# A change to a kernel

A Trainium2 kernel in raw Bass. Each change is traced through the code before it is run; then its result is given, and at the end why.

## The inputs

From the reference program:

~~~python
kernel_name = 'mk_seq_postln_d1_jaxref_r8_1719be'
_drawn_inputs = setup_inputs
def setup_inputs(seed: int=0):
    np.random.seed(seed)
    _w = jnp.asarray
    def _L0_attn_setup():
        import jax, jax.numpy as jnp
        import numpy as np
        import math
        N_HEADS = 16
        WINDOW_SIZE = 128
        DILATION = 4
        def _sparse_mask(S, window, dilation):
            i = jnp.arange(S)[:, None]
            j = jnp.arange(S)[None, :]
            win = (j <= i) & (j >= i - window + 1)
            base = i - window - dilation
            dil = (j <= base) & (jnp.mod(base - j, dilation) == 0)
            return win | dil
        key = jax.random.key(seed)
        k1, k2, k3 = jax.random.split(key, 3)
        B, S, D = (2, 256, 128)
        x = jax.random.normal(k1, (B, S, D), dtype=jnp.float32)
        qkv = 0.01 * jax.random.normal(k2, (3 * D, D), dtype=jnp.float32)
        wo = 0.01 * jax.random.normal(k3, (D, D), dtype=jnp.float32)
        return {'x': x, 'qkv': qkv, 'wo': wo}
    _L0_attn_in = _L0_attn_setup()
    def _L0_ffn_setup():
        import jax, jax.numpy as jnp
        import numpy as np
        NUM_EXPERTS = 8
        TOP_K = 2
        D = 128
        H = 4 * D
        B, S = (4, 256)
        key = jax.random.key(seed)
        ks = jax.random.split(key, 8)
        s = 0.02
        return {'x': jax.random.normal(ks[0], (B, S, D), dtype=jnp.float32), 'gate_w': jax.random.normal(ks[1], (NUM_EXPERTS, D), dtype=jnp.float32) * s, 'gate_b': jnp.zeros((NUM_EXPERTS,), dtype=jnp.float32), 'w1': jax.random.normal(ks[2], (NUM_EXPERTS, D, H), dtype=jnp.float32) * s, 'b1': jnp.zeros((NUM_EXPERTS, H), dtype=jnp.float32), 'w2': jax.random.normal(ks[3], (NUM_EXPERTS, H, D), dtype=jnp.float32) * s, 'b2': jnp.zeros((NUM_EXPERTS, D), dtype=jnp.float32)}
    _L0_ffn_in = _L0_ffn_setup()
    _d = {'L0_attn_x': _L0_attn_in['x'], 'L0_attn_qkv': _L0_attn_in['qkv'], 'L0_attn_wo': _L0_attn_in['wo'], 'L0_ffn_gate_w': _L0_ffn_in['gate_w'], 'L0_ffn_gate_b': _L0_ffn_in['gate_b'], 'L0_ffn_w1': _L0_ffn_in['w1'], 'L0_ffn_b1': _L0_ffn_in['b1'], 'L0_ffn_w2': _L0_ffn_in['w2'], 'L0_ffn_b2': _L0_ffn_in['b2']}
    _x0 = _d['L0_attn_x']
    _d['L0_attn_x'] = jax.random.normal(jax.random.fold_in(jax.random.key(seed), 1), (8, 512, 128), dtype=_x0.dtype)
    del _x0
    return _d
def setup_inputs(seed=0):
    import zlib
    import numpy as np
    out = dict(_drawn_inputs(seed))
    spreads = {'L0_ffn_gate_b': (0.0, 0.1), 'L0_ffn_b1': (0.0, 0.485), 'L0_ffn_b2': (0.0, 0.1)}
    factors = {'L0_attn_qkv': 8.0, 'L0_attn_wo': 8.0}
    for name, (base, spread) in spreads.items():
        noise = np.random.default_rng([zlib.crc32(name.encode()), seed]).standard_normal(out[name].shape)
        drawn = base * np.exp(spread * noise) if base else spread * noise
        out[name] = jnp.asarray(drawn.astype(out[name].dtype))
    for name, factor in factors.items():
        out[name] = (out[name] * factor).astype(out[name].dtype)
    return out
~~~

## The kernel

This version passes the check below. Parts that the changes do not touch are left out, as marked.

~~~python
from contextlib import ExitStack
import concourse.bass as bass
from concourse import mybir
FP32 = mybir.dt.float32
FP32R = mybir.dt.float32r
BF16 = mybir.dt.bfloat16
ALU = mybir.AluOpType
ACT = mybir.ActivationFunctionType
AX = mybir.AxisListType
B, S, D = 8, 512, 128
H, DH = 16, 8
P = 128
NB = S // P
TB = B * NB
WINDOW, DILATION = 128, 4
E, FH = 8, 512
NCH = FH // P
CH = E * NCH
EPS = 1e-5
SCALE = float(DH) ** -0.5
MASKED = -1e30
BELOW = -3e38
G = 4
# ... lines 24 to 29 stand in the diff
KEY_CHUNKS = [[(0, 0)], [(1, 0)], [(2, 0), (3, 256)]]
# ... lines 31 to 38 stand in the diff
BODY_LAST = sorted(MAXES[:3] + POST)
START = ["w0", "w1", "w2", "w3", "gw", "b1", "xT", "q", "k", "V", "m0"]
BASE_MID = len(START) + len(BODY_FIRST)
BASE_LAST = BASE_MID + len(BODY_MID) * (B - 2)
BASE_TAIL = BASE_LAST + len(BODY_LAST)
def is_at(b, n):
    return isinstance(b, int) and b == n
def body_steps(b):
    return BODY_FIRST if is_at(b, 0) else BODY_LAST if is_at(b, B - 1) else BODY_MID
def in_body(b, name):
    k = [n for _, n in body_steps(b)].index(name) + 1
    if is_at(b, 0):
        return len(START) + k
    if is_at(b, B - 1):
        return BASE_LAST + k
    return BASE_MID + len(BODY_MID) * (b - 1) + k
def side_of(name, b):
    if name in ("xT", "q", "k", "V", "m0"):
        return START.index(name) + 1 if is_at(b, 0) else in_body(b - 1, name)
    if name in ("m1", "m2", "m3"):
        return in_body(b, name)
    if is_at(b, B - 1):
# ... lines 61 to 67 stand in the diff
        return 3 * B if is_at(f, B - 1) else 2 + 2 + 3 * f + 1
    k = 1 if name == "wT" else 2
    if is_at(f, 0):
        return k
# ... lines 72 to 78 stand in the diff
            return ctx.enter_context(nc.sbuf_tensor(name, shape, dt))
        def pb(name):
            return ctx.enter_context(nc.psum_tensor(name, [P, S], FP32))
        def sem(name):
            return ctx.enter_context(nc.semaphore(name))
        QS = sb("QS", [P, 2, H, S], FP32R)
        KS = sb("KS", [P, 2, UNITS, S], FP32R)
        split = sb("split", [P, 4, S], FP32R)
        PR = sb("PR", [P, 2, G, PW])
        VA = sb("VA", [P, 2, NB, H, 2 * VW])
        yT_all = sb("yT_all", [P, B, S])
        logits = sb("logits", [P, TB, E])
        w_all = sb("w_all", [P, TB, 2, E], FP32R)
# ... lines 92 to 97 stand in the diff
        mask_q = sb("mask_q", [P, S], BF16)
        mask_k = sb("mask_k", [P, S], BF16)
        idf = sb("idf", [P, P])
        idb = sb("idb", [P, P], BF16)
        sel = sb("sel", [2 * E, E, P], FP32R)
# ... lines 103 to 109 stand in the diff
        b2s = sb("b2s", [2 * E, D])
        gbias = sb("gbias", [P, E])
        rank = sb("rank", [P, E])
        mx = sb("mx", [P, 2, NB, G])
        rec = sb("rec", [P, 2, NB, G, 2])
        stats = sb("stats", [P, NB, 6])
        mean_var = sb("mean_var", [P, NB, 2])
        var_eps = sb("var_eps", [P, NB])
        rstd = sb("rstd", [P, NB])
        minus_half = sb("minus_half", [P, NB])
        gs = sb("gs", [P, 8, TB])
        w_tok = sb("w_tok", [P, NB, 2, E])
        wT = sb("wT", [2 * E, 2, S], FP32R)
        m_row = wT[0:G, :, :]
        ST = [pb(f"ST{i}") for i in range(3)]
        SM = [pb(f"SM{i}") for i in range(2)]
        OP = [pb(f"OP{i}") for i in range(2)]
        SIDE = pb("SIDE")
# ... lines 128 to 134 stand in the diff
        cleared_dve, cleared_pool, idb_ready = sem("cleared_dve"), sem("cleared_pool"), sem("idb_ready")
# ... lines 136 to 142 stand in the diff
        h_filled, gelu_done, hhi_done, hlo_done = sem("h_filled"), sem("gelu_done"), sem("hhi_done"), sem("hlo_done")
        w2_done, wb_filled, wb_copied = sem("w2_done"), sem("wb_filled"), sem("wb_copied")
        scaled, added, ff_filled, ff_drained = sem("scaled"), sem("added"), sem("ff_filled"), sem("ff_drained")
        wtok_ready, ff_step, out_in = sem("wtok_ready"), sem("ff_step"), sem("out_in")
        sel_in, sel_ready = sem("sel_in"), sem("sel_ready")
        past_wait = sem("past_wait")
        var_ready, rstd_ready = sem("var_ready"), sem("rstd_ready")
        prf = PR[:, :, :, :].rearrange("p a g c -> p (a g c)")
        hf = [prf[:, S * i:S * (i + 1)] for i in range(4)]
        wb_sb = [prf[:, S * (4 + i):S * (5 + i)] for i in range(2)]
        part = [prf[:, S * (6 + i):S * (7 + i)] for i in range(2)]
        acc = [prf[:, S * (8 + i):S * (9 + i)] for i in range(2)]
        out_sb = [prf[:, S * (10 + i):S * (11 + i)] for i in range(2)]
        W2 = [prf[:, S * (12 + e):S * (13 + e)].rearrange("p (c d) -> p c d", c=NCH) for e in range(E)]
# ... lines 157 to 159 left out
        STACK_IN = 16 * 2 * G
# ... lines 161 to 169 left out
        def own_wait(eng):
            eng.sem_inc(past_wait, 1)
# ... lines 172 to 174 left out
        def _(sp):
            sp.dma_start(idf[:], ident[:, :]).then_inc(const_in, 16)
            for i in range(3):
                sp.dma_start(wrows[:, i, :], qkv[i * D:(i + 1) * D, :]).then_inc(const_in, 16)
            sp.dma_start(wrows[:, 3, :], wo[:, :]).then_inc(const_in, 16)
            sp.dma_start(grows[0:E, :], gate_w[:, :]).then_inc(const_in, 16)
            sp.dma_start(grows[32:64, :], b1.rearrange("e (c p) -> (e c) p", p=P)).then_inc(const_in, 16)
            sp.dma_start(x_in[:], x_v[0]).then_inc(x_loaded, 16)
            sp.dma_start(mask_q[:], maskq[:, :]).then_inc(mask_in, 16)
            sp.dma_start(mask_k[:], maskk[:, :]).then_inc(mask_in, 16)
            sp.dma_start(b2s[0:E, :], b2[:, :]).then_inc(mask_in, 16)
            sp.dma_start(b2s[E:2 * E, :], b2[:, :]).then_inc(mask_in, 16)
            sp.dma_start(gbias[:], gate_b.rearrange("(o e) -> o e", o=1).broadcast_to([P, E])).then_inc(mask_in, 16)
            sp.dma_start(select_in, select[:, :]).then_inc(sel_in, 16)
            sp.dma_start(y[:], x_v[0]).then_inc(xres_loaded, 16)
            def m_rows(b, p, s):
                sp.wait_ge(side_drained, side_of(f"m{s}", b))
                for g in range(G):
                    sp.dma_start(QS[32 * g + ROW_M:32 * g + ROW_M + 1, p, G * g + s, :].bitcast(FP32),
                                 m_row[g:g + 1, s % 2, :].bitcast(FP32)).then_inc(mrow_in, 16)
            def stacks(b, p):
                for j, name in enumerate("qk"):
                    sp.wait_ge(side_drained, side_of(name, b))
                    for t, lo in enumerate([(0, 0, 1), (0, 1, 0)][j]):
                        sp.dma_start(scratch[j, P * t:P * (t + 1)],
                                     split[:, 2 * j + lo, :].bitcast(FP32)).then_inc(scratch_in, 16)
# ... lines 201 to 213 stand in the diff
            sp.dma_start(x_in[:], x_v[1]).then_inc(x_loaded, 16)
            m_rows(0, 0, 0)
            sp.wait_ge(sel_ready, 1)
            sp.dma_start(W1[:], w1.rearrange("e d f -> d e f")).then_inc(w1_in, 16)
            def body(b, p):
                m_rows(b, p, 1)
                if not is_at(b, B - 1):
                    if not is_at(b, 0):
                        sp.wait_ge(st_filled, b * (SLOTS * NC3))
                        own_wait(nc.sync)
                        sp.wait_ge(stack_in, (b + 1) * STACK_IN)
                        own_wait(nc.sync)
                    else:
                        sp.wait_ge(stack_in, STACK_IN)
                    stacks(b + 1, 1 - p)
                m_rows(b, p, 2)
                m_rows(b, p, 3)
                if not is_at(b, 0):
                    sp.wait_ge(side_filled, side_of("yT", b - 1))
                    sp.dma_start(y[:], at_batch(x_v, b)).then_inc(xres_loaded, 16)
                if not is_at(b, B - 1):
                    sp.wait_ge(side_filled, side_of("xT", b + 1))
                    own_wait(nc.sync)
                    sp.dma_start(x_in[:], at_batch(x_v, (b + 2) % B)).then_inc(x_loaded, 16)
                    m_rows(b + 1, 1 - p, 0)
            batches(sp, body)
            sp.wait_ge(pv_done, B * UNITS)
            for e in range(E):
                sp.dma_start(W2[e], w2[e].rearrange("(c p) d -> p c d", p=P)).then_inc(w2_in[e], 16)
            def store(f, p):
                sp.wait_ge(ff_drained, ff_side_of("out", f))
                sp.dma_start(at_batch(out_v, f), out_sb[p].rearrange("p (k d) -> p k d", k=NB)).then_inc(out_in, 16)
            batches(sp, store)
            sp.wait_ge(out_in, 16 * (B + 1))
            sp.wait_ge(x_loaded, 16 * (B + 1))
            sp.wait_ge(scratch_in, B * SCRATCH_IN + 32)
        @block.gpsimd
        def _(pool):
            nc.gpsimd.sem_inc(kept, 1)
            nc.gpsimd.sem_inc(out_in, 16)
            nc.gpsimd.memset(KS[:, 1].bitcast(FP32), 0.0)
            nc.gpsimd.memset(VA[:], 0.0)
            nc.gpsimd.memset(minus_half[:], -0.5)
# ... lines 257 to 270 stand in the diff
                for k in range(NB):
# ... lines 272 to 280 stand in the diff
                if e == 0:
                    pool.wait_ge(ff_drained, ff_side_of("b2", f))
                else:
                    pool.wait_ge(added, f * E + e)
                nc.gpsimd.tensor_tensor(acc[p], acc[p], part[e % 2], ALU.add).then_inc(added, 1)
            def ff_body(f, p):
                for e in range(E):
                    add(f, p, e)
                    if e == 1 and not is_at(f, 0):
                        power(f - 1 + B)
            batches(pool, ff_body)
            power(B - 1 + B)
        @block.scalar
        def _(act):
            def copy_side(dst, src, name, b, scale=None):
                act.wait_ge(side_filled, side_of(name, b))
                if scale is None:
                    return nc.scalar.copy(dst, src)
# ... lines 299 to 307 stand in the diff
                    copy_side(split[:, 2 * "qk".index(name), :], SIDE[:], name, b).then_inc(hi_ready, 1)
                elif name == "V":
                    if is_at(b, 0):
                        act.wait_ge(cleared_pool, 1)
                        act.wait_ge(cleared_dve, 1)
                    elif not is_at(b, 1):
                        act.wait_ge(pv_done, (b - 1) * UNITS)
                    src = SIDE[:].rearrange("p (k h t d) -> p k h t d", k=NB, t=2, d=DH)
                    for t in range(2):
                        last = copy_side(VA[:, p, :, t::2, VW * t:VW * t + DH], src[:, :, :, t, :], name, b)
                    last.then_inc(side_drained, 1)
                elif name[0] == "m":
                    s = int(name[1])
                    u = b * UNITS + s
                    if not (isinstance(u, int) and u < 2):
                        act.wait_ge(mrow_in, (u - 1) * (16 * G))
                    copy_side(m_row[:, s % 2, :], SIDE[0:G, :], name, b, -1.0).then_inc(side_drained, 1)
                elif name == "AT":
                    if not is_at(b, 0):
                        act.wait_ge(kept, b + 1)
                    copy_side(T[:], SIDE[:], name, b).then_inc(side_drained, 1)
                elif name == "yT":
                    copy_side(T[:], SIDE[:], name, b).then_inc(side_drained, 1)
# ... lines 331 to 333 left out
            def copy_o(b, half):
                act.wait_ge(pv_done, b * UNITS + 2 * half + 2)
                if not is_at(b, 0):
                    act.wait_ge(side_filled, side_of("OA" if half == 0 else "OB", b - 1))
                nc.scalar.copy(O_sb[:, half, :], OP[half][:]).then_inc(o_copied, 1)
            for i in range(4):
                act.wait_ge(side_filled, i + 1)
                src = SIDE[:, 0:D]
                if i < 2:
                    src = src.rearrange("p (h d) -> p d h", h=H)
                    nc.scalar.copy(WT[:, i, :].rearrange("p (d h) -> p d h", h=H), src).then_inc(side_drained, 1)
                else:
                    nc.scalar.copy(WT[:, i, :], src).then_inc(side_drained, 1)
            act.wait_ge(side_filled, 5)
            nc.scalar.copy(gwT[:], SIDE[:, 0:E]).then_inc(side_drained, 1)
            act.wait_ge(side_filled, 6)
            nc.scalar.copy(b1T[:], SIDE[:, 0:CH]).then_inc(side_drained, 1)
            for name in START[6:]:
                evacuate(name, 0, 0)
            def body(b, p):
                for i in range(SLOTS):
                    s, g = divmod(i, G)
                    u = b * UNITS + s
                    if g == 0 and not (isinstance(u, int) and u < 2):
                        act.wait_ge(pv_done, u - 1)
                    for c in range(NC3):
                        act.wait_ge(st_filled, b * (SLOTS * NC3) + i * NC3 + c + 1)
                        n = CHUNK_AT[c + 1] - CHUNK_AT[c]
                        nc.scalar.activation(PR[:, s % 2, g, CHUNK_AT[c]:CHUNK_AT[c + 1]], ST[c][:, 0:n],
                                             ACT.Exp, scale=SCALE).then_inc(exp_done, 1)
                        if c == 1:
                            for name in [n for j, n in body_steps(b) if j == i]:
                                if name in ("xT", "q", "k", "V", "m0"):
                                    evacuate(name, b + 1, 1 - p)
                                elif name[0] == "m":
                                    evacuate(name, b, p)
                                else:
                                    evacuate(name, b - 1, 1 - p)
                    if i == 4 and not is_at(b, 0):
                        copy_o(b - 1, 1)
                    if i == 12:
                        copy_o(b, 0)
# ... lines 376 to 380 left out
            def copy_wT(f, p):
                act.wait_ge(ff_filled, ff_side_of("wT", f))
                nc.scalar.copy(wT[:, p, :], SIDE[0:2 * E, :]).then_inc(ff_drained, 1)
            def hidden_hi(f, m):
# ... lines 385 to 388 left out
                nc.scalar.copy(KS[:, 0, m % 4, :], hf[m % 4]).then_inc(hhi_done, 1)
            def ff_body(f, p):
                for m in range(CH):
# ... lines 392 to 399 left out
                        hidden_hi(f - 1, CH - 1)
                    if m % NCH == 1:
                        e = m // NCH
                        act.wait_ge(wb_filled, f * E + e + 1)
# ... lines 404 to 418 stand in the diff
            nc.vector.memset(OP[0][:], 0.0)
            nc.vector.memset(OP[1][:], 0.0)
            nc.vector.memset(QS[:, 0].bitcast(FP32), 0.0)
            dve.wait_ge(cleared_pool, 1)
# ... lines 423 to 427 left out
            nc.vector.tensor_copy(idb[:], idf[:]).then_inc(idb_ready, 1)
            def chain(sem_, before, per):
                k = [0]
                def step(ins):
                    k[0] += 1
                    ins.then_inc(sem_, 1)
                    dve.wait_ge(sem_, before + k[0])
                    assert k[0] <= per
                return step
            def low_part(name, b):
                j = "qk".index(name)
                dve.wait_ge(hi_ready, b * 2 + j + 1)
                nc.vector.tensor_tensor(split[:, 2 * j + 1, :], SIDE[:], split[:, 2 * j, :].bitcast(FP32),
                                        ALU.subtract).then_inc(side_drained, 1)
            def maxima(b, p, s, g, c):
                u = b * UNITS + s
                if g + c == 0 and not (isinstance(u, int) and u < 2):
                    s2 = (s + 2) % UNITS
                    dve.wait_ge(side_filled, side_of(f"m{s2}", b if s >= 2 else b - 1))
                n = b * (SLOTS * NC3) + (G * s + g) * NC3 + c
                dve.wait_ge(smax_filled, n + 1)
                own_wait(nc.vector)
                for qb, at in QUERY_CHUNKS[c]:
                    w = (qb + 1) * P
                    sm = SM[(g + c) % 2][:, at:at + w]
                    last = nc.vector.tensor_tensor_reduce(
# ... lines 454 to 475 stand in the diff
                    half = "OA OB".split().index(name)
                    step = chain(norm_step, b * 2 + half, 1)
                    o = SIDE[:].rearrange("p (k g w) -> p k g w", k=NB, g=G)
                    step(nc.vector.reciprocal(rec[:, half], o[:, :, :, DH:2 * VW:VW]))
                    a = att[:].rearrange("p k (g s d) -> p k g s d", g=G, s=UNITS)
                    for t in range(2):
                        last = nc.vector.tensor_tensor(
                            a[:, :, :, 2 * half + t, :], o[:, :, :, VW * t:VW * t + DH],
                            rec[:, half, :, :, t].unsqueeze(3).broadcast_to([P, NB, G, DH]), ALU.mult)
                    last.then_inc(side_drained, 1)
                elif name == "proj":
                    step = chain(ln_step, b * 2, 2)
                    dve.wait_ge(xres_loaded, (b + 1) * 16)
# ... lines 489 to 495 stand in the diff
                        gbias[:, :].unsqueeze(1).broadcast_to([P, NB, E]), ALU.add).then_inc(side_drained, 1)
            def gate():
                step = chain(gate_step, 0, 20)
                V = nc.vector
                gt = [prf[:, S * 4 + TB * E * i:S * 4 + TB * E * (i + 1)].rearrange("p (k e) -> p k e", e=E) for i in range(5)]
                wide = lambda a: a.unsqueeze(2).broadcast_to([P, TB, E])
                ranks = rank[:, :].unsqueeze(1).broadcast_to([P, TB, E])
                dve.wait_ge(side_drained, side_of("gate", B - 1))
                dve.wait_ge(pv_done, B * UNITS)
                step(V.tensor_reduce(gs[:, 0, :], logits[:], AX.X, ALU.max))
                step(V.tensor_tensor(gt[0], logits[:], wide(gs[:, 0, :]), ALU.is_equal))
                step(V.tensor_tensor(gt[1], gt[0], ranks, ALU.mult))
                step(V.tensor_reduce(gs[:, 1, :], gt[1], AX.X, ALU.max))
                step(V.tensor_tensor(gt[2], gt[1], wide(gs[:, 1, :]), ALU.is_equal))
                step(V.tensor_scalar_mul(gt[1], gt[2], BELOW))
                step(V.tensor_tensor(gt[0], gt[1], logits[:], ALU.add))
                step(V.tensor_reduce(gs[:, 2, :], gt[0], AX.X, ALU.max))
                V.tensor_tensor(gs[:, 4, :], gs[:, 2, :], gs[:, 0, :], ALU.subtract).then_inc(gdiff_ready, 1)
                step(V.tensor_tensor(gt[1], gt[0], wide(gs[:, 2, :]), ALU.is_equal))
# ... lines 515 to 533 left out
            def body(b, p):
                for i in range(SLOTS):
                    s, g = divmod(i, G)
                    for c in range(NC3):
                        if not (is_at(b, B - 1) and s >= 2):
                            maxima(*unit_of(b, p, s + 2), g, c)
                        if c == 1:
                            for name in [n for j, n in body_steps(b) if j == i]:
                                if name in ("q", "k"):
                                    low_part(name, b + 1)
                                elif name in ("OA", "OB", "proj", "gate"):
                                    post(name, b - 1)
# ... lines 546 to 548 left out
            def take_w(f):
                dve.wait_ge(kept, f + 2)
# ... lines 551 to 554 left out
            def split_y(f, p):
                nc.vector.tensor_copy(split[:, 2 * p, :], yT_of(f)).then_inc(y_split, 1)
                dve.wait_ge(y_split, f * 2 + 1)
                nc.vector.tensor_tensor(split[:, 2 * p + 1, :], yT_of(f), split[:, 2 * p, :].bitcast(FP32),
                                        ALU.subtract).then_inc(y_split, 1)
            def start_sum(f, p):
                dve.wait_ge(ff_filled, ff_side_of("b2", f))
                nc.vector.tensor_tensor(acc[p], SIDE[:], yT_of(f), ALU.add).then_inc(ff_drained, 1)
            def split_w(e):
# ... lines 564 to 566 left out
                for j, w, done in ((0, W1[:, e, :], w1_split), (1, prf[:, S * (12 + e):S * (13 + e)], w2_split)):
                    nc.vector.tensor_copy(QS[:, j, 2 * e, :], w).then_inc(done, 1)
                    dve.wait_ge(done, 2 * e + 1)
                    nc.vector.tensor_tensor(QS[:, j, 2 * e + 1, :], w, QS[:, j, 2 * e, :].bitcast(FP32),
                                            ALU.subtract).then_inc(done, 1)
            def weigh(f, e):
                dve.wait_ge(w2_done, f * CH + (e + 1) * NCH)
                dve.wait_ge(wb_copied, f * E + e + 1)
# ... lines 575 to 586 stand in the diff
                    if is_at(f, 0) and m % NCH == 0 and m // NCH + 1 < E:
                        split_w(m // NCH + 1)
                    dve.wait_ge(hhi_done, n + 1)
                    nc.vector.tensor_tensor(KS[:, 1, m % 4, :], hf[m % 4], KS[:, 0, m % 4, :].bitcast(FP32),
                                            ALU.subtract).then_inc(hlo_done, 1)
                    if m % NCH == 3:
                        e = m // NCH - 1
                        if e >= 0:
# ... lines 595 to 609 stand in the diff
            split_y(0, 0)
            split_w(0)
# ... lines 612 to 618 stand in the diff
            def side(name, b):
                pe.wait_ge(side_drained, side_of(name, b) - 1)
            def blocks(k):
                return slice(k * P, (k + 1) * P)
            def side_step(name, b):
                side(name, b)
                if name == "xT":
                    pe.wait_ge(x_loaded, (b + 1) * 16)
# ... lines 627 to 636 stand in the diff
                    for k in range(NB):
                        last = nc.tensor.transpose(SIDE[0:G, blocks(k)], mx[:, s % 2, k, :], idf[:])
                elif name in ("OA", "OB"):
                    half = "OA OB".split().index(name)
                    pe.wait_ge(o_copied, b * 2 + half + 1)
                    for k in range(NB):
                        last = nc.tensor.transpose(SIDE[:, blocks(k)], O_sb[:, half, blocks(k)], idf[:])
                elif name == "AT":
                    for k in range(NB):
                        last = nc.tensor.transpose(SIDE[:, blocks(k)], att[:, k, :], idf[:])
                elif name == "proj":
                    for k in range(NB):
                        last = mm(SIDE[:, blocks(k)], T[:, blocks(k)], WT[:, 3, :], start=True, stop=True)
                elif name == "yT":
                    pe.wait_ge(y_ready, b + 1)
                    for k in range(NB):
                        last = nc.tensor.transpose(SIDE[:, blocks(k)], y[:, k, :], idf[:])
                elif name == "gate":
                    for k in range(NB):
                        last = mm(SIDE[:, k * E:(k + 1) * E], T[:, blocks(k)], gwT[:], start=True, stop=True)
                last.then_inc(side_filled, 1)
            def scores_for_max(b, p, s, g, c):
                n = b * (SLOTS * NC3) + (G * s + g) * NC3 + c
                if not (isinstance(n, int) and n < 2):
                    pe.wait_ge(smax_read, n - 1)
                for qb, at in QUERY_CHUNKS[c]:
                    w = (qb + 1) * P
                    last = mm(SM[(g + c) % 2][:, at:at + w], QS[:, p, G * g + s, blocks(qb)], KS[:, p, s, 0:w],
                              start=True, stop=True)
                last.then_inc(smax_filled, 1)
            def scores(b, p, s, g, c):
                n = b * (SLOTS * NC3) + (G * s + g) * NC3 + c
                if not (isinstance(n, int) and n < 3):
# ... lines 670 to 682 stand in the diff
                        pe.wait_ge(o_copied, b * 2 - 1 + s // 2)
                for g in range(G):
                    last = mm(OP[s // 2][32 * g:32 * g + 2 * VW, kb * P:S], VA[:, p, kb, G * g + s, :],
                              PR[:, s % 2, g, OFF[kb]:OFF[kb] + S - kb * P],
                              start=(s % 2 == 0 and kb == 0), stop=(s % 2 == 1 and kb == NB - 1), skip_group_check=True)
                if kb == NB - 1:
                    last.then_inc(pv_done, 1)
            def side_steps_of(b, i):
                for name in [n for j, n in body_steps(b) if j == i]:
                    if name in ("xT", "q", "k", "V", "m0"):
# ... lines 693 to 698 left out
            for i in range(4):
                if i:
                    pe.wait_ge(side_drained, i)
                nc.tensor.transpose(SIDE[:, 0:D], wrows[:, i, :], idf[:]).then_inc(side_filled, 1)
            pe.wait_ge(side_drained, 4)
            nc.tensor.transpose(SIDE[:, 0:E], grows[0:E, :], idf[0:E, 0:E]).then_inc(side_filled, 1)
            pe.wait_ge(side_drained, 5)
            nc.tensor.transpose(SIDE[:, 0:CH], grows[32:32 + CH, :], idf[32:32 + CH, 32:32 + CH]).then_inc(side_filled, 1)
# ... lines 707 to 717 left out
            def body(b, p):
                for i in range(SLOTS):
                    s, g = divmod(i, G)
                    if g == 0:
                        pe.wait_ge(mrow_in, (b * UNITS + s + 1) * (16 * G))
                    if i == 8 and not is_at(b, B - 1):
                        pe.wait_ge(stack_in, (b + 2) * STACK_IN)
                    for c in range(NC3):
                        scores(b, p, s, g, c)
                        if not (is_at(b, B - 1) and s >= 2):
                            scores_for_max(*unit_of(b, p, s + 2), g, c)
                        if c == 1:
                            side_steps_of(b, i)
                    if s:
                        outputs(b, p, s - 1, g)
                    elif not is_at(b, 0):
                        outputs(b - 1, 1 - p, UNITS - 1, g)
# ... lines 735 to 739 left out
            def weights_T(f, p):
                pe.wait_ge(ff_drained, ff_side_of("wT", f) - 1)
# ... lines 742 to 744 left out
                last.then_inc(ff_filled, 1)
            def biases(f, p):
                pe.wait_ge(ff_drained, ff_side_of("b2", f) - 1)
                mm(SIDE[:], b2s[:], wT[:, p, :].bitcast(FP32), start=True, stop=True).then_inc(ff_filled, 1)
            def result(f, p):
                pe.wait_ge(ff_drained, ff_side_of("out", f) - 1)
# ... lines 751 to 753 left out
                last.then_inc(ff_filled, 1)
            def spread(f, p, e):
                if not (is_at(f, 0) and e == 0):
                    pe.wait_ge(wb_copied, f * E + e)
                mm(WB[:], sel[:, e, :], wT[:, p, :], start=True, stop=True).then_inc(wb_filled, 1)
# ... lines 759 to 771 left out
            def second_product(f, m):
# ... lines 773 to 778 left out
                for k, (a, b_) in enumerate(((0, 0), (0, 1), (1, 0))):
                    last = mm(OE[e % 2][:], QS[:, 1, 2 * e + a, c * P:(c + 1) * P], KS[:, b_, m % 4, :],
                              start=(c == 0 and k == 0), stop=(c == NCH - 1 and k == 2))
                last.then_inc(w2_done, 1)
            def ff_body(f, p):
                for m in range(CH):
                    if m % NCH == 0:
                        spread(f, p, m // NCH)
                    first_product(f, p, m)
                    if m >= LAG:
                        second_product(f, m - LAG)
                    elif not is_at(f, 0):
                        second_product(f - 1, CH + m - LAG)
# ... lines 792 to 800 stand in the diff
            pe.wait_ge(sel_ready, 1)
            batches(pe, ff_body)
            for m in range(CH - LAG, CH):
                second_product(B - 1, m)
            result(B - 1, 1)
def kernel(**inputs):
    import numpy as np
# ... lines 808 to 811 left out
    i = np.arange(P)[:, None]
    j = np.arange(P)[None, :]
    def allowed(d):
        far = i + d * P - j
        return ((far >= 0) & (far < WINDOW)) | ((far >= WINDOW + DILATION) & (far % DILATION == 0))
# ... lines 817 to 826 stand in the diff
    build(nc, *aps, out)
    r = run_bass_kernel_spmd(nc, [{f"in_{k}": v for k, v in data.items()}], core_ids=[0])
    return r.results[0]["out"]
INPUTS = ["L0_attn_x", "L0_attn_qkv", "L0_attn_wo", "L0_ffn_gate_w", "L0_ffn_gate_b", "L0_ffn_w1", "L0_ffn_b1",
          "L0_ffn_w2", "L0_ffn_b2"]
~~~

## The check

Each version is built for the chip and then run in the instruction-level simulator with its race detector on. The run must end, and the outputs must be finite and agree with the reference within bounds. A version can fail by a data race, a semaphore race, a deadlock, NaN or inf, wrong values, a read of memory that it has not written, or a refusal by the build. The simulator fills memory that was never written with NaN and refuses most reads of bytes that still belong to an earlier tile. The race detector takes semaphore waits and drains, with what follows from them, as order. Queue order serves between TensorE's matmuls and transposes, except in the row-tile case below; on another engine it does not order a compute instruction's write after an earlier compute instruction's read, whatever the distance. It also counts as data races, when nothing orders them, two engines on one PSUM bank and 32-partition quadrant, reads included; two matmuls from different row tiles of one tiling mode into one bank and quadrant; and two Pool instructions in which different Q7 cores both read or both write the same 16 partitions, the cores being counted from each operand's start partition. A wait on an engine's compute instruction covers its earlier compute instructions. Most reads of SBUF or PSUM bytes last written under another tensor's name are refused, padding included.

## Change 1, to the kernel above

~~~diff
--- before.py
+++ after.py
@@ -24,6 +24,8 @@
 UNITS = 4
 SLOTS = G * UNITS
 ROW_M = 24
+FAR = DILATION
+ROWS = ROW_M + 1 + FAR
 VW = DH + 1
 OFF = [0, 512, 896, 1152]
 PW = 1280
@@ -31,8 +33,8 @@
 CHUNK_AT = [0, 512, 896, 1280]
 QUERY_CHUNKS = [[(3, 0)], [(2, 0), (0, 384)], [(1, 0)]]
 NC3 = 3
-PREP = [(0, "xT"), (2, "q"), (3, "k"), (4, "V")]
-POST = [(6, "OA"), (7, "OB"), (8, "AT"), (10, "proj"), (11, "yT"), (12, "gate")]
+PREP = [(0, "xT"), (2, "q"), (3, "k"), (10, "V")]
+POST = [(4, "OA"), (6, "OB"), (7, "AT"), (8, "proj"), (12, "yT"), (14, "gate")]
 MAXES = [(1, "m1"), (5, "m2"), (9, "m3"), (13, "m0")]
 BODY_FIRST = sorted(PREP + MAXES)
 BODY_MID = sorted(PREP + MAXES + POST)
@@ -61,7 +63,8 @@
         return BASE_TAIL + [n for _, n in POST].index(name) + 1
     return in_body(b + 1, name)
 FF_POST = [(10, "out")]
-FF_PREP = [(16, "wT"), (20, "b2")]
+FF_PREP = [(20, "wT"), (24, "b2")]
+FINISH_AT = [12, 13, 16, 17]
 LAG = 3
 def ff_side_of(name, f):
     if name == "out":
@@ -72,7 +75,7 @@
     if is_at(f, 1):
         return 2 + k
     return 2 + 2 + 3 * (f - 2) + 1 + k
-def build(nc, x, qkv, wo, gate_w, gate_b, w1, b1, w2, b2, maskq, maskk, ident, select, out):
+def build(nc, x, qkv, wo, gate_w, gate_b, w1, b1, w2, b2, maskq, maskk, stack_rows, ident, select, out):
     ctx = ExitStack()
     with ctx:
         def sb(name, shape, dt=FP32):
@@ -92,6 +95,7 @@
         W1 = sb("W1", [P, E, FH])
         x_in = sb("x_in", [P, NB, D])
         y = sb("y", [P, NB, D])
+        xT = sb("xT", [P, S])
         T = sb("T", [P, S])
         O_sb = sb("O_sb", [P, 2, S])
         att = sb("att", [P, NB, D])
@@ -103,7 +107,6 @@
         wrows = W1[:, 4, :].rearrange("p (i d) -> p i d", i=4)
         grows = W1[:, 6, 0:P]
         select_in = W1[0:2 * E, 0:2, :].rearrange("j a c -> j (a c)")
-        row_of = [W1[0:H, 5, :], W1[0:H, 7, :]]
         WT = sb("WT", [P, 4, D])
         gwT = sb("gwT", [P, E])
         b1T = sb("b1T", [P, CH])
@@ -128,7 +131,7 @@
         HB = ST + [OP[1]]
         OE = SM
         WB = OP[0]
-        scratch = nc.dram_tensor("scratch", [2, 3 * P + H, S], FP32, kind="Internal").ap()
+        scratch = nc.dram_tensor("scratch", [2, ROWS * H, S], FP32, kind="Internal").ap()
         const_in, mask_in, w1_in = sem("const_in"), sem("mask_in"), sem("w1_in")
         x_loaded, xres_loaded = sem("x_loaded"), sem("xres_loaded")
         w2_in = [sem(f"w2_in{e}") for e in range(E)]
@@ -136,7 +139,7 @@
         side_filled, side_drained = sem("side_filled"), sem("side_drained")
         hi_ready, scratch_in, stack_in, mrow_in = sem("hi_ready"), sem("scratch_in"), sem("stack_in"), sem("mrow_in")
         smax_filled, smax_read = sem("smax_filled"), sem("smax_read")
-        st_filled, exp_done, pv_done, o_copied = sem("st_filled"), sem("exp_done"), sem("pv_done"), sem("o_copied")
+        st_filled, exp_done, masked, pv_done, o_copied = sem("st_filled"), sem("exp_done"), sem("masked"), sem("pv_done"), sem("o_copied")
         norm_step, ln_step, y_ready = sem("norm_step"), sem("ln_step"), sem("y_ready")
         gate_step, gexp_ready, gdiff_ready, kept = sem("gate_step"), sem("gexp_ready"), sem("gdiff_ready"), sem("kept")
         w1_split, w2_split, y_split = sem("w1_split"), sem("w2_split"), sem("y_split")
@@ -201,13 +204,13 @@
                 sp.wait_ge(scratch_in, (b + 1) * SCRATCH_IN + 32)
                 for j in range(2):
                     for g in range(G):
-                        rows = slice(32 * g, 32 * g + ROW_M + 1)
+                        rows = slice(32 * g, 32 * g + ROWS)
                         dst = KS[rows, p, :, :] if j else QS[rows, p, 4 * g:4 * g + 4, :]
                         src = scratch[j].rearrange("(r h) c -> r h c", h=H)[:, 4 * g:4 * g + 4, :]
                         sp.dma_start(dst.bitcast(FP32), src).then_inc(stack_in, 16)
+            for j in range(2):
+                sp.dma_start(scratch[j, 3 * P:ROWS * H], stack_rows[j]).then_inc(scratch_in, 16)
             sp.wait_ge(cleared_dve, 1)
-            for j in range(2):
-                sp.dma_start(scratch[j, 3 * P:3 * P + H], row_of[j]).then_inc(scratch_in, 16)
             stacks(0, 0)
             sp.wait_ge(cleared_pool, 1)
             sp.wait_ge(side_filled, side_of("xT", 0))
@@ -257,14 +260,17 @@
             nc.gpsimd.memset(QS[:, 1].bitcast(FP32), 0.0).then_inc(cleared_pool, 1)
             pool.wait_ge(sel_in, 16)
             nc.gpsimd.tensor_copy(sel[:].rearrange("j e p -> j (e p)"), select_in).then_inc(sel_ready, 1)
-            def body(b, p):
-                if is_at(b, 0):
-                    return
-                keep(b - 1)
+            def mask_own(b, s):
+                pool.wait_ge(exp_done, (b * UNITS + s + 1) * (G * NC3))
+                own_wait(nc.gpsimd)
+                for kb in range(NB):
+                    own = PR[:, s % 2, :, OFF[kb]:OFF[kb] + P]
+                    nc.gpsimd.affine_select(own, own, pattern=[[0, G], [1, P]], compare_op=ALU.is_ge, fill=0.0,
+                                            base=0, channel_multiplier=-1).then_inc(masked, 1)
             def power(count):
                 pool.wait_ge(var_ready, count + 1)
                 nc.gpsimd.tensor_tensor(rstd[:], var_eps[:], minus_half[:], ALU.pow).then_inc(rstd_ready, 1)
-            def keep(f):
+            def normalise(f):
                 power(f)
                 pool.wait_ge(rstd_ready, f + 1)
                 own_wait(nc.gpsimd)
@@ -272,9 +278,20 @@
                     last = nc.gpsimd.tensor_scalar(y[:, k, :], y[:, k, :], mean_var[:, k, 0:1], rstd[:, k:k + 1],
                                                    ALU.subtract, ALU.mult)
                 last.then_inc(y_ready, 1)
+            def keep(f):
                 pool.wait_ge(side_drained, side_of("yT", f))
                 nc.gpsimd.tensor_copy(yT_all[:, bass.ds(f, 1), :].rearrange("p o c -> p (o c)"), T[:, :]).then_inc(kept, 1)
+            def body(b, p):
+                mask_own(b, 0)
+                mask_own(b, 1)
+                if not is_at(b, 0):
+                    normalise(b - 1)
+                mask_own(b, 2)
+                if not is_at(b, 0):
+                    keep(b - 1)
+                mask_own(b, 3)
             batches(pool, body)
+            normalise(B - 1)
             keep(B - 1)
             def add(f, p, e):
                 pool.wait_ge(scaled, f * E + e + 1)
@@ -299,9 +316,7 @@
                 return nc.scalar.mul(dst, src, scale)
             def evacuate(name, b, p):
                 if name == "xT":
-                    if not (is_at(b, 0) or is_at(b, 1)):
-                        act.wait_ge(kept, b - 1)
-                    copy_side(T[:], SIDE[:], name, b).then_inc(side_drained, 1)
+                    copy_side(xT[:], SIDE[:], name, b).then_inc(side_drained, 1)
                 elif name in "qk":
                     if not is_at(b, 0):
                         act.wait_ge(scratch_in, b * SCRATCH_IN + 32)
@@ -404,15 +419,13 @@
                         if not (is_at(f, 0) and e < 2):
                             act.wait_ge(scaled, f * E + e - 1)
                         nc.scalar.copy(wb_sb[e % 2], WB[:]).then_inc(wb_copied, 1)
-                    if m == 17 and not is_at(f, B - 1):
+                    if m == 21 and not is_at(f, B - 1):
                         copy_wT(f + 1, 1 - p)
             copy_wT(0, 0)
             batches(act, ff_body)
             hidden_hi(B - 1, CH - 1)
         @block.vector
         def _(dve):
-            nc.vector.memset(row_of[0], 0.0)
-            nc.vector.memset(row_of[1], 1.0)
             for e in range(E):
                 nc.vector.memset(rank[:, e:e + 1], float(E - e))
             nc.vector.memset(KS[:, 0].bitcast(FP32), 0.0)
@@ -454,22 +467,16 @@
                         out=sm, in0=sm, in1=mask_q[:, S - w:S], scale=1.0,
                         scalar=BELOW, op0=ALU.add, op1=ALU.max, accum_out=mx[:, s % 2, qb, g:g + 1])
                 last.then_inc(smax_read, 1)
-            def layer_norm(src, dst, step, count):
+            def bn_stats(src, step):
                 for k in range(NB):
                     last = nc.vector.bn_stats(stats[:, k, :], src[:, k, :])
                 step(last)
+            def variance(step):
                 own_wait(nc.vector)
                 for k in range(NB):
                     last = nc.vector.bn_aggr(mean_var[:, k, :], stats[:, k, :])
                 step(last)
                 nc.vector.tensor_scalar_add(var_eps[:], mean_var[:, :, 1], EPS).then_inc(var_ready, 1)
-                if dst is None:
-                    return
-                dve.wait_ge(rstd_ready, count + 1)
-                for k in range(NB):
-                    last = nc.vector.tensor_scalar(dst[:, k, :], src[:, k, :], mean_var[:, k, 0:1], rstd[:, k:k + 1],
-                                                   ALU.subtract, ALU.mult)
-                return last
             def post(name, b):
                 dve.wait_ge(side_filled, side_of(name, b))
                 if name in ("OA", "OB"):
@@ -489,7 +496,8 @@
                     last = nc.vector.tensor_tensor(y[:], SIDE[:].rearrange("p (k d) -> p k d", k=NB), y[:], ALU.add)
                     last.then_inc(side_drained, 1)
                     dve.wait_ge(side_drained, side_of(name, b))
-                    layer_norm(y, None, step, b)
+                    bn_stats(y, step)
+                    variance(step)
                 elif name == "gate":
                     nc.vector.tensor_tensor(
                         logits[:, bass.ds(b * NB, NB), :], SIDE[:, 0:NB * E].rearrange("p (k e) -> p k e", k=NB),
@@ -575,12 +583,24 @@
                 if not (is_at(f, 0) and e < 2):
                     dve.wait_ge(added, f * E + e - 1)
                 nc.vector.tensor_tensor(part[e % 2], OE[e % 2][:], wb_sb[e % 2], ALU.mult).then_inc(scaled, 1)
-            def finish(f, p):
-                dve.wait_ge(ff_filled, ff_side_of("out", f))
-                dve.wait_ge(out_in, (f + 1) * 16)
-                step = chain(ff_step, f * 2, 2)
+            def finish(f, p, steps):
+                result = SIDE[:].rearrange("p (k d) -> p k d", k=NB)
                 dst = out_sb[p].rearrange("p (k d) -> p k d", k=NB)
-                layer_norm(SIDE[:].rearrange("p (k d) -> p k d", k=NB), dst, step, f + B).then_inc(ff_drained, 1)
+                step = chain(ff_step, f * 2 + min(steps), 2)
+                if 0 in steps:
+                    dve.wait_ge(ff_filled, ff_side_of("out", f))
+                    bn_stats(result, step)
+                if 1 in steps:
+                    variance(step)
+                if 2 in steps:
+                    dve.wait_ge(rstd_ready, f + B + 1)
+                    dve.wait_ge(out_in, (f + 1) * 16)
+                for k in range(NB):
+                    if 2 + k // 2 in steps:
+                        last = nc.vector.tensor_scalar(dst[:, k, :], result[:, k, :], mean_var[:, k, 0:1],
+                                                       rstd[:, k:k + 1], ALU.subtract, ALU.mult)
+                if 3 in steps:
+                    last.then_inc(ff_drained, 1)
             def ff_body(f, p):
                 for m in range(CH):
                     n = f * CH + m
@@ -595,15 +615,15 @@
                             weigh(f, e)
                         elif not is_at(f, 0):
                             weigh(f - 1, E - 1)
-                    if m == 12 and not is_at(f, 0):
-                        finish(f - 1, 1 - p)
+                    if m in FINISH_AT and not is_at(f, 0):
+                        finish(f - 1, 1 - p, [FINISH_AT.index(m)])
                     if not is_at(f, B - 1):
-                        if m == 14:
+                        if m == 22:
                             dve.wait_ge(ff_filled, ff_side_of("wT", f))
                             take_w(f + 1)
-                        if m == 21:
+                        if m == 26:
                             start_sum(f + 1, 1 - p)
-                        if m == 24:
+                        if m == 28:
                             split_y(f + 1, 1 - p)
             gate()
             take_w(0)
@@ -612,7 +632,7 @@
             start_sum(0, 0)
             batches(dve, ff_body)
             weigh(B - 1, E - 1)
-            finish(B - 1, 1)
+            finish(B - 1, 1, [0, 1, 2, 3])
         @block.tensor
         def _(pe):
             mm = nc.tensor.matmul
@@ -627,10 +647,10 @@
                     for k in range(NB):
                         last = nc.tensor.transpose(SIDE[:, blocks(k)], x_in[:, k, :], idf[:])
                 elif name in ("q", "k"):
-                    last = mm(SIDE[:], WT[:, "qk".index(name), :], T[:], start=True, stop=True)
+                    last = mm(SIDE[:], WT[:, "qk".index(name), :], xT[:], start=True, stop=True)
                 elif name == "V":
                     for k in range(NB):
-                        last = mm(SIDE[:, blocks(k)], T[:, blocks(k)], WT[:, 2, :], start=True, stop=True)
+                        last = mm(SIDE[:, blocks(k)], xT[:, blocks(k)], WT[:, 2, :], start=True, stop=True)
                 elif name[0] == "m":
                     s = int(name[1])
                     pe.wait_ge(smax_read, (b * UNITS + s + 1) * (G * NC3))
@@ -670,13 +690,16 @@
                     pe.wait_ge(exp_done, n - 2)
                 for kb, at in KEY_CHUNKS[c]:
                     w = S - kb * P
-                    mm(ST[c][:, at:at + w], KS[:, p, s, blocks(kb)], QS[:, p, G * g + s, kb * P:S],
-                       start=True, stop=False)
-                    last = mm(ST[c][:, at:at + w], idb[:], mask_k[:, 0:w], start=False, stop=True)
+                    to = 2 * P if kb == 0 else w
+                    last = mm(ST[c][:, at:at + w], KS[:, p, s, blocks(kb)], QS[:, p, G * g + s, kb * P:S],
+                              start=True, stop=w == P, skip_group_check=True)
+                    if to > P:
+                        last = mm(ST[c][:, at + P:at + to], idb[:], mask_k[:, P:to], start=False, stop=True,
+                                  skip_group_check=True)
                 last.then_inc(st_filled, 1)
             def outputs(b, p, s, kb):
+                pe.wait_ge(masked, (b * UNITS + s) * NB + kb + 1)
                 if kb == 0:
-                    pe.wait_ge(exp_done, (b * UNITS + s + 1) * (G * NC3))
                     if s == 0:
                         pe.wait_ge(side_drained, side_of("V", b))
                     if s % 2 == 0 and not is_at(b, 0):
@@ -792,9 +815,9 @@
                     if m == 10 and not is_at(f, 0):
                         result(f - 1, 1 - p)
                     if not is_at(f, B - 1):
-                        if m == 16:
+                        if m == 20:
                             weights_T(f + 1, 1 - p)
-                        if m == 20:
+                        if m == 24:
                             biases(f + 1, 1 - p)
             weights_T(0, 0)
             biases(0, 0)
@@ -817,10 +840,15 @@
     masks = [np.where(allowed(d), 0.0, MASKED).astype(ml_dtypes.bfloat16) for d in (0, 1, 2, 3)]
     maskq = np.concatenate(masks[::-1], axis=1)
     maskk = np.concatenate([np.ascontiguousarray(m.T) for m in masks], axis=1)
+    token, residue = np.arange(S)[None, :], np.arange(FAR)[:, None]
+    rows_q = np.where((token >= 2 * P) & (token % FAR != residue), MASKED, 0.0)
+    rows_k = np.where((token < P) & (token % FAR == residue), 1.0, 0.0)
+    stack_rows = np.stack([np.repeat(np.concatenate([np.full((1, S), one), rows]), H, axis=0)
+                           for one, rows in ((0.0, rows_q), (1.0, rows_k))]).astype(np.float32)
     ident = np.eye(P, dtype=np.float32)
     select = np.repeat(np.tile(np.eye(E, dtype=np.float32), (2, 1)), P, axis=1)
     data = {k: np.ascontiguousarray(inputs[k]) for k in INPUTS}
-    data.update(maskq=maskq, maskk=maskk, ident=ident, select=select)
+    data.update(maskq=maskq, maskk=maskk, stack_rows=stack_rows, ident=ident, select=select)
     nc = bacc.Bacc("TRN2", target_bir_lowering=False, num_devices=1)
     aps = [nc.dram_tensor(f"in_{k}", v.shape, my.dt.from_np(v.dtype), kind="ExternalInput").ap() for k, v in data.items()]
     out = nc.dram_tensor("out", (B, S, D), FP32, kind="ExternalOutput").ap()
~~~

### Trace

1. Hunks in order.
   - Constants: `FAR=4`, `ROWS=29`. PREP and POST move: V to slot 10, OA 4, OB 6, AT 7, proj 8, yT 12, gate 14. FF_PREP goes from 16/20 to 20/24, and `FINISH_AT` is new.
   - New operand `stack_rows`, new buffer `xT`, `row_of` removed, `scratch` widened, new semaphore `masked`.
   - SP: stack DMAs take 29 rows; the row DMAs move ahead of the `cleared_dve` wait.
   - Pool: `mask_own`; `keep` split into `normalise` and `keep`.
   - ACT: xT goes to its own buffer; `copy_wT` moves from m=17 to 21.
   - DVE: the two `row_of` memsets go; `layer_norm` is split; `finish` runs in four steps. `take_w` 14 to 22, `start_sum` 21 to 26, `split_y` 24 to 28.
   - PE: q, k and V read `xT`; `scores` masks fewer columns; `outputs` waits on `masked`; `weights_T` 16 to 20, `biases` 20 to 24.
   - Host: builds `stack_rows`.

2. Do the shapes fit? `scratch` has 29*16 = 464 rows. `stack_rows` is (1+4) rows repeated 16 times, so 80, and `3 * P:ROWS * H` is 384:464, also 80. Row 24 is still ROW_M; each group uses 32g..32g+28, inside its 32. The two DMAs add 32 to `scratch_in`, the constant in every wait. `xT` adds 2 KiB; the printed tensors total 206096 bytes against about 212992 usable, so space holds.

3. Does the mask arithmetic hold? For keys below 128 and queries from 256 on, the extra rows add MASKED when the residues modulo 4 differ. In that region far is at least 129, so a multiple of 4 is at least 132, which matches `allowed`. Key block 0 takes the identity mask at d=1, block 1 at d=1 and 2, block 2 at d=1. The diagonal blocks are masked by `affine_select`, which keeps i - j >= 0 and zeroes the rest. The extra MASKED in the max scores gives about -2e30, finite and above BELOW.

4. Accumulation in ST: with c=2, kb=2 starts over columns 0:256, the mask adds to 128:256, then kb=3 starts at 256:384 and nothing accumulates afterwards. The Trainium skill says a start clears bits, not data, so the kb=2 sums survive.

5. Is PR ordered? `mask_own` waits for `(u+1)*12` exps, selects in place, and increments `masked` four times. `outputs` waits for `u*4+kb+1`. Rewriting needs `pv_done >= u-1`, which follows those outputs. The removed `exp_done` wait is thus carried through Pool.

6. Can Pool stall the attention loop? Middle batch: PE at slots 8 to 11 needs unit 1 masked, which stands before `normalise(b-1)`. Slots 12 to 15 need unit 2, after `normalise(b-1)`, whose variance comes from proj at slot 8. The yT step at slot 12 c==1 precedes the keep, and unit 3 is needed only in the next batch. No cycle forms here.

7. `T` and `xT`: the AT copy waits `kept >= b+1`, meaning `keep(b-1)` has read T. `xT` is overwritten only after `side_filled` for the next xT, and PE issues that after V's matmuls, which complete in program order by the skill's TensorE page. Closed by `copy_side`'s wait.

8. `finish` steps: `ff_step` counts f*2+1 at m=12 and f*2+2 at m=13. Pool's `power` follows `add(f,p,1)`, fed by `weigh(f,1)` at m=11, so `rstd_ready` can arrive before DVE's m=16. SIDE stays owned until `ff_drained` at m=17, ahead of wT at 20.

9. FFN weights, before the change: DVE ran `take_w(f + 1)` at m=14, PE transposed at m=16, ACT copied at m=17. After it, DVE takes at m=22, PE transposes at m=20 and ACT copies at m=21. Does the consumer now come before its producer? `take_w(0)` and `weights_T(0, 0)` before the loop pair up by index. DVE's `dve.wait_ge(ff_filled, ff_side_of("wT", f))` before `take_w(f + 1)` shows one `w_tok` being reused: it waits until the transpose for f has read it. So `weights_T(f + 1)` needs `take_w(f + 1)`.

10. Run at f=0. PE issues `first_product` for m=20, then `second_product(0, 17)`, then `weights_T(1, 1)`. The `ff_drained` wait there is 2, already met by `copy_wT(0)` and `start_sum(0)`. The inner lines of `weights_T` and of `take_w` are left out; the semaphore `wtok_ready` exists, and no other printed line uses it. If PE waits there for the weights of token block 1, it stops before `first_product` of m=21.

11. Can DVE still reach m=22? Each trip has `dve.wait_ge(hhi_done, n + 1)` before the `if m == 22` test. `hhi_done` for m=21 comes from ACT's `hidden_hi`, fed by the hidden activation that PE has not yet produced. DVE therefore stops at m=21. ACT at m=21 likewise depends on PE. The circle is PE m=20, `take_w(1)`, `hhi_done` for m=21, `first_product` m=21, PE m=20. It exists on every schedule, at the first trip.

12. Were there no `wtok_ready` wait in the unseen lines, PE would transpose the weights of block 0 for block 1, with nothing ordering DVE's later overwrite; that would be a race or wrong values, not a pass. The printed reuse wait makes the semaphore wait far more likely.

13. Other moved pairs: `biases` at PE m=24 needs wT copied by ACT at m=21, and `start_sum` at DVE m=26 consumes `biases` afterwards. These keep producer before consumer, so only `take_w` is inverted.

14. Weighing: the attention rewrite closes at each place examined. The inversion of `take_w` at m=22 against `weights_T` at m=20 is certain in program order and is met at f=0. A hang is expected once the feed-forward loop reaches m=20; a race on `w_tok` is the lesser alternative.

Verdict before the run: it deadlocks (chance of passing: 4 in 100).

### Result

The version deadlocked.

~~~text
DeadlockException: Deadlock detected!
simulate(): machine quiescent with 43 timeline(s) still parked — deadlock:
  core 0 I-1766: parked on SemWait { wait: SyncWait { sync_type: semaphore, id: 139, ant_name: Some("h_filled"), wait_mode: sem_ge_imm, wait_value: Some(22), wait_reg: None }, receive_overhead_ns: 4 }
  core 0 I-344: parked on SemWait { wait: SyncWait { sync_type: semaphore, id: 149, ant_name: Some("ff_drained"), wait_mode: sem_ge_imm, wait_value: Some(5), wait_reg: None }, receive_overhead_ns: 0 }
  core 0 I-3965: parked on SemWait { wait: SyncWait { sync_type: semaphore, id: 141, ant_name: Some("hhi_done"), wait_mode: sem_ge_imm, wait_value: Some(21), wait_reg: None }, receive_overhead_ns: 7 }
  core 0 I-611: parked on SemWait { wait: SyncWait { sync_type: semaphore, id: 146, ant_name: Some("scaled"), wait_mode: sem_ge_imm, wait_value: Some(5), wait_reg: None }, receive_overhead_ns: 8 }
  core 0 I-7094: parked on SemWait { wait: SyncWait { sync_type: semaphore, id: 150, ant_name: Some("wtok_ready"), wait_mode: sem_ge_imm, wait_value: Some(2), wait_reg: None }, receive_overhead_ns: 29 }
[cut]
~~~

## Trying a fix

Steps 9 to 11: PE parks on `wtok_ready` 2 in `weights_T(1, 1)`, so ACT waits for `h_filled` 22 and DVE for `hhi_done` 21, trip m=20, one before step 11's. `take_w` must precede that wait; m=18 restores its lead of two trips over m=20.

~~~diff
--- before.py
+++ after.py
@@ -619,5 +619,5 @@
                         finish(f - 1, 1 - p, [FINISH_AT.index(m)])
                     if not is_at(f, B - 1):
-                        if m == 22:
+                        if m == 18:
                             dve.wait_ge(ff_filled, ff_side_of("wT", f))
                             take_w(f + 1)
~~~

DVE needs `hhi_done` 19 at m=18, which PE's products before `weights_T` at m=20 can supply, so `take_w` comes first. `finish` ends at m=17, the old `w_tok` was transposed in the previous loop body, and counts and space stay. `biases` and `start_sum` keep their order. The remaining risk is a race in the split normalisation that the deadlock hid. Chance of passing: 86 in 100.

The patched version passed the check.

The pass confirms that `take_w` at m=18 breaks the cycle; the patched version was not run on a chip. It cures the fault and gives up only the change's m=22 placement. Moving `weights_T`, `copy_wT` and `biases` later is another place, not tried. The link to `wtok_ready` rests on left-out lines. "transposed in the previous loop body" fails at f=0: `weights_T(0, 0)` stands before `batches(pe, ff_body)`.

## Why change 1 failed

The rule comes from the code: a producer may not stand behind something that waits on its consumer. Before the change, `take_w` at m=14 stood ahead of `weights_T` at m=16, and no wait on VectorE before it needed that transpose. By the code a chip would hang too: engines meet only through semaphores, as the Trainium skill's architecture page states (not run there).

The trace in hindsight. The forecast was right, by the right cause. Steps 9 to 11 decided it.

Step 11 is false in "DVE therefore stops at m=21". Its circle through "`hhi_done` for m=21" is a true dependency, but not the wait at which VectorE parks: that one has n=20.

Step 10's wait on `wtok_ready` rested on left-out lines. The message confirms it and so settles step 12's alternative. Step 12 is itself false in "with nothing ordering DVE's later overwrite". Without that wait VectorE would still reach `take_w(1)` only after `hhi_done` 23, which needs PE's `first_product` of m=22, issued after `weights_T(1, 1)`. The overwrite would be ordered after the transposes, so it would not be a race. Step 13's claim that only `take_w` is inverted agrees with the patched version, which moves nothing else and passes. That pass also covers, in the simulator, the attention rewrite of steps 2 to 7 and the split `finish` of step 8, though neither was tested alone.

To carry over. When steps of a pipelined loop are moved to new trip numbers on several engines, list each producer and consumer pair with both new trips. Include the waits that each engine must pass before it reaches its trip.
